# A change to a kernel

A Trainium2 kernel in Tile for eight cores. Each change is traced through the code before it is run; then its result is given, and at the end why.

## The inputs

From the reference program:

~~~python
kernel_name = 'mk_adaln_d1_jaxref_r4_0b277d'
~~~

The reference program's inputs, by name, type and shape, before any split over the cores:

~~~text
L0_attn_x: bfloat16 [2, 2048, 256]
L0_attn_W_q: bfloat16 [256, 256]
L0_attn_b_q: bfloat16 [256]
L0_attn_W_k: bfloat16 [256, 256]
L0_attn_b_k: bfloat16 [256]
L0_attn_W_v: bfloat16 [256, 256]
L0_attn_b_v: bfloat16 [256]
L0_attn_W_o: bfloat16 [256, 256]
L0_attn_b_o: bfloat16 [256]
L0_attn_W_s: bfloat16 [256, 256]
L0_ffn_router_w: bfloat16 [256, 8]
L0_ffn_router_b: bfloat16 [8]
L0_ffn_w1: bfloat16 [8, 256, 1024]
L0_ffn_b1: bfloat16 [8, 1024]
L0_ffn_w2: bfloat16 [8, 1024, 256]
L0_ffn_b2: bfloat16 [8, 256]
L0_c: bfloat16 [2, 256]
L0_wmod: bfloat16 [256, 1536]
~~~

## The kernel

This version passes the check below. Parts that the changes do not touch are left out, as marked.

~~~python
import concourse.bass as bass
import concourse.tile as tile
from concourse import mybir
from concourse.masks import make_identity
from concourse.libnrt import PhysicalAddress, get_dma_mask_from_physical, logical_to_physical_core_id
from concourse.kernels.custom_comms.mesh import tile_mesh_alltoall_device, tile_mesh_allgather_device
BF = mybir.dt.bfloat16
HF = mybir.dt.float16
F32 = mybir.dt.float32
I32 = mybir.dt.int32
U32 = mybir.dt.uint32
A = mybir.AluOpType
ACT = mybir.ActivationFunctionType
X = mybir.AxisListType.X
GRP = [list(range(8))]
CENTER = 4.0
OFF = 4.0
NS = 512
RN = 512 ** 0.5
WARM = 14
FORCE = 0.5
ROUNDS = 5
NP = 4
n4 = 4 // NP
def input_shard_spec():
    hd = ("core_b", "hbm")
    return {
        "L0_attn_W_s": (None, hd),
        "L0_attn_W_k": (None, hd),
        "L0_attn_W_v": (None, hd),
        "L0_attn_b_k": (hd,),
    }
def kernel(tc, ins, outs):
    nc = tc.nc
    out = outs[0]
    ins = {k: v[tuple(slice(None) for _ in v.shape)] for k, v in ins.items()}
    x = ins["L0_attn_x"]
    pid = nc.partition_id()
    bat = pid // 4
    st = tc.sbuf_pool(name="static", bufs=1)
    with st as st, nc.allow_non_contiguous_dma("small strided loads"), nc.allow_low_precision("bf16 compute"):
        body(tc, nc, ins, out, x, pid, bat, st)
def body(tc, nc, ins, out, x, pid, bat, st):
    V, S, G, T, SP = nc.vector, nc.scalar, nc.gpsimd, nc.tensor, nc.sync
    def tl(shape, dt, name):
        return st.tile(shape, dt, name=name)
# ... lines 47 to 54 left out
    S.dma_start(out=cTb[:, :, 0], in_=ins["L0_c"][bass.ds(bat, 1), :].rearrange("b (kt k) -> k (b kt)", k=128))
    cT = tl([128, 2, 2], BF, "cT")
    wmod = tl([128, 2, 1536], BF, "wmod")
# ... lines 58 to 62 left out
    S.dma_start(out=ws[:], in_=ins["L0_attn_W_s"].rearrange("(kt k) n -> k kt n", k=128))
    wk = tl([128, 2, 64], BF, "wk")
    G.dma_start(out=wk[:], in_=ins["L0_attn_W_k"].rearrange("(kt k) n -> k kt n", k=128))
# ... lines 66 to 74 left out
    ET = mybir.EngineType
# ... lines 76 to 79 left out
    identb = tl([128, 128], BF, "identb")
    G.tensor_copy(out=identb[:], in_=identf[:])
    identh = tl([128, 128], HF, "identh")
    G.tensor_copy(out=identh[:], in_=identf[:])
# ... lines 84 to 117 left out
    QT = tl([128, 4, 512], HF, "QT")
    KT = tl([128, 4, 512], HF, "KT")
# ... lines 120 to 123 left out
    recv = tl([128, 4, 8, 64], HF, "recv")
    modr = tl([128, 1024], F32, "modr")
    x1 = tl([128, 4, 256], F32, "x1")
    def silu(dst, src, shape, nm):
        e = tl(shape, F32, nm + "_e")
        S.activation(out=e[:], in_=src, func=ACT.Exp, scale=-1.0)
        V.tensor_scalar(out=e[:], in0=e[:], scalar1=1.0, scalar2=None, op0=A.add)
        V.reciprocal(out=e[:], in_=e[:])
        V.tensor_tensor(out=dst, in0=src, in1=e[:], op=A.mult)
    ap = tc.alloc_tile_pool(name="ap", bufs=1, space=bass.MemoryType.PSUM)
    asb = tc.alloc_tile_pool(name="asb", bufs=2)
    def ps2(name):
        return ap.tile([128, 2, 512], F32, name=name, tag="s", bufs=3)
    mp = [ap, 1]
    def misc(shape, dt, name):
        return mp[0].tile(shape, dt, name=name, tag="misc", bufs=mp[1])
    def accb(shape, dt, name):
        return ap.tile(shape, dt, name=name, tag="acc", bufs=1)
    pw = misc([128, 512], F32, "pw")
    def keep_warm(n):
        for _ in range(n):
            T.matmul(pw[:], lhsT=warm[:, 0:128], rhs=warm[:], start=True, stop=True)
    scb = tl([128, 2, 1], HF, "scb")
    sc2 = tl([128, 2, 2], HF, "sc2")
# ... lines 148 to 152 left out
    def bn(i):
        st6 = asb.tile([128, 4, 6], F32, name="st6")
        for jj in range(4):
            V.bn_stats(out=st6[:, jj, :], in_=x_sb[:, jj, i, :])
            yield
        for jj in range(4):
            V.bn_aggr(out=mv[:, i, jj, :], in_=st6[:, jj, :])
        yield
    def run(*gens):
        for g in gens:
            for _ in g:
                pass
    def nrsqrt(y, v, shape, nm, iters):
        t = asb.tile(shape, F32, name=nm + "t", tag=nm + "t")
        V.tensor_scalar(out=t[:].bitcast(I32), in0=v.bitcast(I32), scalar1=1, scalar2=None, op0=A.logical_shift_right)
        V.tensor_scalar(out=y.bitcast(I32), in0=t[:].bitcast(I32), scalar1=-1.0, scalar2=1597463007.0, op0=A.mult, op1=A.add)
        for _ in range(iters):
            V.scalar_tensor_tensor(out=t[:], in0=v, scalar=0.5, in1=y, op0=A.mult, op1=A.mult)
            V.tensor_tensor(out=t[:], in0=t[:], in1=y, op=A.mult)
            V.scalar_tensor_tensor(out=y, in0=t[:], scalar=-1.5, in1=y, op0=A.add, op1=A.mult)
    def rst(i, n):
        if i < 2:
            S.activation(out=rstd[:, i:i + n, :], in_=mv[:, i:i + n, :, 1], func=ACT.Sqrt, bias=epsb[:])
            yield
            V.reciprocal(out=rstd[:, i:i + n, :], in_=rstd[:, i:i + n, :])
        else:
            ve = asb.tile([128, n, 4], F32, name="ve4")
            V.tensor_scalar(out=ve[:], in0=mv[:, i:i + n, :, 1], scalar1=1e-5, scalar2=None, op0=A.add)
            nrsqrt(rstd[:, i:i + n, :], ve[:], [128, n, 4], "ln1", 2)
        V.scalar_tensor_tensor(out=nmr[:, i:i + n, :], in0=mv[:, i:i + n, :, 0], scalar=-1.0, in1=rstd[:, i:i + n, :], op0=A.mult, op1=A.mult)
        yield
    def xnorm(i, jj, eng):
        if eng is S:
            S.activation(out=xn[:, i, jj, :], in_=x_sb[:, jj, i, :], func=ACT.Identity, scale=rstd[:, i, jj:jj + 1], bias=nmr[:, i, jj:jj + 1])
        else:
            eng.tensor_scalar(out=xn[:, i, jj, :], in0=x_sb[:, jj, i, :], scalar1=mv[:, i, jj, 0:1], scalar2=rstd[:, i, jj:jj + 1], op0=A.subtract, op1=A.mult)
    def prep(i):
        run(bn(i), rst(i, 1))
        for jj in range(4):
            xnorm(i, jj, V)
    def qproj(i, pq):
        for kt in range(2):
            T.matmul(pq, lhsT=wqx[:, kt, :], rhs=hT[:, kt, i, :], start=kt == 0, stop=kt == 1)
            if kt == 0:
                yield
        qo = QT0[:, i, :].rearrange("p (s q j) -> p j s q", s=8, j=4)
        V.tensor_scalar(out=qo, in0=pq.rearrange("p (j s q) -> p j s q", s=8, j=4), scalar1=bqc[:], scalar2=None, op0=A.add)
    def kproj(i, pk):
        for kt in range(2):
            T.matmul(pk, lhsT=wkv[:, kt, 0:128], rhs=hT[:, kt, i, :], start=kt == 0, stop=kt == 1)
        S.activation(out=KT[:, i, :], in_=pk, func=ACT.Identity, bias=bkc[:])
    def vmm(i):
        pv = ps2("pv")
        pvv = pv[:].rearrange("p a (b c) -> p (a b) c", b=2)
        for jj in range(4):
            for kt in range(2):
                T.matmul(pvv[:, jj, 0:192], lhsT=hT[:, kt, i, jj * 128:(jj + 1) * 128], rhs=wkv[:, kt, :], start=kt == 0, stop=kt == 1)
        return pvv
    def vxevac(i, pvv):
        S.copy(out=Vx[:, 4 * i:4 * i + 4, :, 0:16], in_=pvv[:, :, 128:192].rearrange("p t (h d) -> p t h d", h=4))
    def qshift(i, getp):
        pz = getp([128, 512], F32, "pz")
        T.matmul(pz[:], lhsT=Mb[:], rhs=QT0[:, i, :], start=True, stop=True)
        P = asb.tile([128, 512], HF, name="P")
        V.scalar_tensor_tensor(out=P[:], in0=pz[:], scalar=1.0 / 64, in1=QT0[:, i, :], op0=A.mult, op1=A.mult)
        yield
        pe2 = getp([128, 4, 16], F32, "pe2")
        for qt in range(4):
            T.matmul(pe2[:, qt, 0:4], lhsT=P[:, qt * 128:(qt + 1) * 128], rhs=onesS[:], start=True, stop=True)
            T.matmul(pe2[:, qt, 4:12], lhsT=QT0[:, i, qt * 128:(qt + 1) * 128], rhs=kb8[:], start=True, stop=True)
        m16 = asb.tile([128, 4, 8], F32, name="m16")
        V.tensor_copy(out=m16[:], in_=pe2[:, :, 4:12])
        va = asb.tile([128, 4, 4], F32, name="va")
        V.tensor_tensor(out=va[:], in0=m16[:, :, 0:4], in1=m16[:, :, 0:4], op=A.mult)
        V.scalar_tensor_tensor(out=va[:], in0=pe2[:, :, 0:4], scalar=64.0, in1=va[:], op0=A.mult, op1=A.subtract)
        V.tensor_scalar(out=va[:], in0=va[:], scalar1=1e-12, scalar2=1e30, op0=A.max, op1=A.min)
        y = asb.tile([128, 4, 4], F32, name="y_")
        if i == 0:
            S.activation(out=y[:], in_=va[:], func=ACT.Sqrt)
        else:
            nrsqrt(y[:], va[:], [128, 4, 4], "sd", 1)
        V.scalar_tensor_tensor(out=m16[:, :, 0:4], in0=m16[:, :, 0:4], scalar=-OFF, in1=m16[:, :, 4:8], op0=A.add, op1=A.add)
        if i == 0:
            V.scalar_tensor_tensor(out=sh[:, :, :, 16], in0=y[:], scalar=-CENTER, in1=m16[:, :, 0:4], op0=A.mult, op1=A.subtract)
        else:
            V.scalar_tensor_tensor(out=y[:], in0=y[:], scalar=CENTER, in1=va[:], op0=A.mult, op1=A.mult)
            V.tensor_tensor(out=sh[:, :, :, 16], in0=y[:], in1=m16[:, :, 0:4], op=A.subtract)
        yield
        yield 0
        psh = getp([128, 512], F32, "psh")
        for qt in range(4):
            T.matmul(psh[:, qt * 128:(qt + 1) * 128], lhsT=sh[:, qt, :, :].rearrange("p h c -> p (h c)"), rhs=identh[:], start=True, stop=True)
        V.tensor_tensor(out=QT[:, i, :], in0=psh[:], in1=QT0[:, i, :], op=A.add)
    def kvfill(i):
        pt = misc([128, 2, 512], HF, "ptf")
        for jj in range(4):
            for kt in range(2):
                T.transpose(pt[:, kt, jj * 128:(jj + 1) * 128], xn[:, i, jj, kt * 128:(kt + 1) * 128], identh[:])
        for kt in range(2):
            V.tensor_scalar(out=hT[:, kt, i, :], in0=pt[:, kt, :], scalar1=sacol[:, 2 + kt:3 + kt], scalar2=sacol[:, kt:kt + 1], op0=A.mult, op1=A.add)
        yield
        pk = misc([128, 512], F32, "pkf")
        for kt in range(2):
            T.matmul(pk[:], lhsT=wkv[:, kt, 0:128], rhs=hT[:, kt, i, :], start=kt == 0, stop=kt == 1)
        V.tensor_scalar(out=KT[:, i, :], in0=pk[:], scalar1=bkc[:], scalar2=None, op0=A.add)
        yield
        pv = misc([128, 4, 64], F32, "pvf")
        for jj in range(4):
            for kt in range(2):
                T.matmul(pv[:, jj, :], lhsT=hT[:, kt, i, jj * 128:(jj + 1) * 128], rhs=wkv[:, kt, 128:192], start=kt == 0, stop=kt == 1)
        V.tensor_copy(out=Vx[:, 4 * i:4 * i + 4, :, 0:16], in_=pv[:].rearrange("p t (h d) -> p t h d", h=4))
        yield
    steps = [(i, kt) for i in range(4) for kt in range(16)]
    pes = {}
    accs = {}
    ahead = [0]
    def qk(t):
        while ahead[0] <= min(t, 127):
            s, hp = divmod(ahead[0], 2)
            ahead[0] += 1
            i, kt = steps[s]
            ps = ps2("ps")
            for hh in range(2):
                r = slice(64 * hp + 32 * hh, 64 * hp + 32 * hh + 32)
                T.matmul(ps[:, hh, :], lhsT=KT[r, kt // 4, (kt % 4) * 128:(kt % 4) * 128 + 128], rhs=QT[r, i, :], start=True, stop=True)
            pe = asb.tile([128, 2, 512], BF, name="pe", tag="pe", bufs=8)
            S.activation(out=pe[:], in_=ps[:], func=ACT.Exp)
            pes.setdefault(s, []).append(pe)
    wqT = tl([128, 2, 256], HF, "wqT")
    wqx = tl([128, 2, 128], HF, "wqx")
    bqc = tl([128, 1], F32, "bqc")
    bkc = tl([128, 1], F32, "bkc")
    wsf = [wsx[:, ct, :, :].rearrange("p h d -> p (h d)") for ct in range(2)]
    if True:
        keep_warm(WARM)
        run(bn(0))
        silu(scb[:], cTb[:], [128, 2, 1], "sb1")
        S.activation(out=nmr[0:1, 3, 0:1], in_=epsb[0:1, :], func=ACT.Sqrt)
        ptr = ps2("ptr")
        ptrb = ptr[:].rearrange("p a b -> p (a b)").bitcast(BF)[:, 0:512].rearrange("p (a b) -> p a b", a=2)
        for kt in range(2):
            for mt in range(2):
                T.transpose(ptrb[:, mt, kt * 128:(kt + 1) * 128], wq[:, kt, mt * 128:(mt + 1) * 128], identb[:])
        psm = accb([128, 4], F32, "psm")
        for m in range(4):
            for kt in range(2):
                T.matmul(psm[:, m:m + 1], lhsT=wmod[:, kt, m * 128:(m + 1) * 128], rhs=scb[:, kt, :], start=kt == 0, stop=kt == 1)
        G.tensor_copy(out=brow[:, :, 0:16], in_=bkr[:].rearrange("p (h d) -> p h d", h=4))
        G.tensor_copy(out=wsx[:, :, :, 0:16], in_=ws[:].rearrange("p k (h d) -> p k h d", h=4))
        G.tensor_copy(out=wkv[:, :, 0:128].rearrange("p k (h d) -> p k h d", h=4)[:, :, :, 0:16],
                      in_=wk[:].rearrange("p k (h d) -> p k h d", h=4))
        G.tensor_copy(out=wkv[:, :, 128:192], in_=wv[:])
# ... lines 305 to 310 left out
        for jj in range(4):
            xnorm(0, jj, S if jj % 2 else V)
        V.tensor_copy(out=sacol[:, 0:2], in_=psm[:, 0:2])
        V.tensor_scalar(out=sacol[:, 2:4], in0=psm[:, 2:4], scalar1=1.0, scalar2=None, op0=A.add)
        for kt in range(2):
            G.tensor_scalar(out=wkd[:, kt, :], in0=wkv[:, kt, 0:128], scalar1=sacol[:, 2 + kt:3 + kt], scalar2=RN, op0=A.mult, op1=A.mult)
        G.tensor_copy(out=sah[:], in_=sacol[:, 0:2])
        S.copy(out=wqT[:], in_=ptrb)
        keep_warm(2)
        pt0 = [ps2("pt0")[:, 0, 0:256].bitcast(HF), accb([128, 256], F32, "pt0")[:].bitcast(HF)]
        for kt in range(2):
# ... lines 322 to 326 left out
        S.activation(out=hT[:, 0, 0, :], in_=pt0[0], func=ACT.Identity, scale=sacol[:, 2:3], bias=sacol[:, 0:1])
        V.tensor_scalar(out=hT[:, 1, 0, :], in0=pt0[1], scalar1=sacol[:, 3:4], scalar2=sacol[:, 1:2], op0=A.mult, op1=A.add)
# ... lines 329 to 336 left out
        for kt in range(2):
            T.matmul(psw[0:1, 1, 128:256], lhsT=sah[:, kt:kt + 1], rhs=wkv[:, kt, 0:128], start=kt == 0, stop=kt == 1)
        S.mul(out=wqx[:], in_=psw[:, 0, 0:256].rearrange("p (a b) -> p a b", a=2), mul=0.25)
        S.mul(out=bqc[:], in_=psw[:, 1, 0:1], mul=0.25)
        V.tensor_scalar(out=pm[:], in0=pi[:], scalar1=31, scalar2=None, op0=A.bitwise_and)
        V.tensor_scalar(out=e16[:], in0=pm[:], scalar1=16.0, scalar2=None, op0=A.is_equal)
        V.tensor_tensor(out=bkc[:], in0=psw[:, 1, 1:2], in1=e16[:], op=A.add)
        V.tensor_scalar(out=kb8[:, 4:8], in0=maskB[:], scalar1=psw[:, 1, 1:2], scalar2=None, op0=A.mult)
        V.tensor_scalar(out=krow[:], in0=psw[0:1, 1, 128:256], scalar1=RN, scalar2=None, op0=A.mult)
# ... lines 346 to 350 left out
        S.copy(out=Kx[:, 0:4, :], in_=pv0[:, :, 0:128])
# ... lines 352 to 354 left out
        for kt in range(2):
            T.matmul(pm2[:, 0:128], lhsT=wkd[:, kt, :], rhs=wkd[:, kt, :], start=kt == 0, stop=False)
        T.matmul(pm2[:, 0:128], lhsT=krow[:], rhs=krow[:], start=False, stop=False)
        for t in range(nt):
            T.matmul(pm2[:, 0:128], lhsT=Kx[:, t, :], rhs=Kx[:, t, :], start=False, stop=t == nt - 1)
        T.matmul(pm2[:, 128:129], lhsT=krow[:], rhs=rone[:], start=True, stop=False)
        for t in range(nt):
            T.matmul(pm2[:, 128:129], lhsT=Kx[:, t, :], rhs=Vx[:, t, 0, 16:17], start=False, stop=t == nt - 1)
        V.tensor_tensor(out=Mb[:], in0=pm2[:, 0:128], in1=maskA[:], op=A.mult)
        V.tensor_scalar(out=kb8[:, 0:4], in0=maskB[:], scalar1=pm2[:, 128:129], scalar2=0.5 / NS, op0=A.mult, op1=A.mult)
        next(r1)
        xnorm(1, 1, G)
        xnorm(1, 3, G)
        g0 = qshift(0, lambda sh_, dt, nm: accb(sh_, dt, nm))
        next(g0)
        kproj(0, p0[:, 1, :])
        xnorm(1, 0, V)
        next(g0)
        keep_warm(5)
        xnorm(1, 2, V)
        run(g0)
        kv1 = kvfill(1)
        next(kv1)
        silu(sc2[:], cT[:], [128, 2, 2], "sb2")
        qk(2)
        next(kv1)
        prep(2)
        pg = tl([128, 1], I32, "pg")
        V.tensor_scalar(out=pg[:], in0=pi[:], scalar1=15, scalar2=None, op0=A.bitwise_and)
        gcol = tl([128, 1], F32, "gcol")
        V.tensor_scalar(out=gcol[:], in0=pg[:], scalar1=1.0, scalar2=None, op0=A.add)
        iof = tl([128, 128], F32, "iof")
        G.iota(iof[:], [[1, 128]], base=0, channel_multiplier=0, allow_small_or_imprecise_dtypes=True)
        ioh = tl([128, 128], HF, "ioh")
        G.tensor_copy(out=ioh[:], in_=iof[:])
        maskG = tl([128, 16], HF, "maskG")
        V.tensor_scalar(out=maskG[:], in0=iof[:, 1:17], scalar1=gcol[:], scalar2=None, op0=A.is_equal)
    manual.__exit__(None, None, None)
    SP.dma_start(out=wmod[:, :, 512:1536], in_=wmr[:, :, 512:1536])
    xresb = tl([128, 4, 256], BF, "xresb")
    for b in range(2):
        xo = x[b, :, :].rearrange("(s p i) d -> s p i d", s=8, i=4)
        SP.dma_start(out=xresb[64 * b:64 * b + 64, :, :], in_=xo[bass.ds(pid, 1), :, :, :].rearrange("o p i d -> (o p) i d"))
    allo = tl([128, NP, 8, n4 * 256], BF, "allo")
    wo = tl([128, 4, 256], BF, "wo")
    G.memset(wo[:], 0.0)
    for h in range(4):
        SP.dma_start(out=wo[32 * h:32 * h + 16, :, :], in_=ins["L0_attn_W_o"].rearrange("(g h d) n -> h d g n", g=4, h=4)[h, :, :, :])
    won = tl([128, 2, 256], BF, "won")
    SP.dma_start(out=won[:], in_=ins["L0_attn_W_o"].rearrange("(kt k) n -> k kt n", k=128))
    bvc = tl([128, 2], BF, "bvc")
    SP.dma_start(out=bvc[:], in_=ins["L0_attn_b_v"].rearrange("(kt k) -> k kt", k=128))
    bor = tl([1, 256], BF, "bor")
    SP.dma_start(out=bor[:], in_=ins["L0_attn_b_o"].unsqueeze(0))
    rw = tl([128, 2, 8], BF, "rw")
    SP.dma_start(out=rw[:], in_=ins["L0_ffn_router_w"].rearrange("(kt k) e -> k kt e", k=128))
    rwf = tl([128, 2, 8], F32, "rwf")
    rb = tl([1, 8], BF, "rb")
    SP.dma_start(out=rb[:], in_=ins["L0_ffn_router_b"].unsqueeze(0))
    rbf = tl([1, 8], F32, "rbf")
    G.tensor_copy(out=rwf[:], in_=rw[:])
    G.tensor_copy(out=rbf[:], in_=rb[:])
    b1r = tl([64, 128], BF, "b1r")
    SP.dma_start(out=b1r[:], in_=ins["L0_ffn_b1"].rearrange("e (m k) -> (e m) k", k=128))
    b2 = tl([128, 8, 256], BF, "b2")
    SP.dma_start(out=b2[:], in_=ins["L0_ffn_b2"].unsqueeze(0).to_broadcast([128, 8, 256]))
    w1 = tl([128, 8, 2, 1024], BF, "w1")
    w2 = tl([128, 8, 8, 256], BF, "w2")
    for e in range(8):
        SP.dma_start(out=w1[:, e, :, :], in_=ins["L0_ffn_w1"][e, :, :].rearrange("(kt k) f -> k kt f", k=128))
# ... lines 425 to 431 left out
    off = tl([128, 4, 8], F32, "off")
    oh = hT[:].rearrange("p k i (c t) -> p (k i c) t", c=4).rearrange("p (i e) t -> p i e t", i=4)
    ohT = xx[:, 0:2, :, :].rearrange("p a b d -> p (a b d)").rearrange("p (e i t) -> p e i t", e=8, i=4)
    xg = xx[:, 2, :, :].rearrange("p b d -> p (b d)").rearrange("p (k e t) -> p k e t", k=2, e=8)
    y = xx[:, 3, :, :]
    thrc8 = tl([128, 8], F32, "thrc8")
    def modstage():
        yield
        scx = tl([128, 2, 2, 64], HF, "scx")
        for b in range(2):
            for kt in range(2):
                V.tensor_copy(out=scx[:, kt, b, :], in_=sc2[:, b, kt:kt + 1].to_broadcast([128, 64]))
        for n in range(1, 3):
            pmd = misc([128, 512], F32, "pmd")
            for kt in range(2):
                T.matmul(pmd[:], lhsT=scx[:, kt, :, :].rearrange("p b t -> p (b t)"), rhs=wmod[:, kt, n * 512:(n + 1) * 512], start=kt == 0, stop=kt == 1)
                if kt == 0:
                    yield
            V.tensor_copy(out=modr[:, (n - 1) * 512:n * 512], in_=pmd[:])
            yield
        for idx in (0, 3):
            g = modr[:, idx * 256:(idx + 1) * 256]
            sgn = asb.tile([128, 256], F32, name="hn")
            G.tensor_scalar(out=sgn[:], in0=g, scalar1=0.0, scalar2=2.0, op0=A.is_ge, op1=A.mult)
            G.tensor_scalar(out=sgn[:], in0=sgn[:], scalar1=-1.0, scalar2=None, op0=A.add)
            G.tensor_tensor(out=g, in0=g, in1=sgn[:], op=A.mult)
            G.tensor_scalar(out=g, in0=g, scalar1=0.25, scalar2=None, op0=A.max)
            G.tensor_tensor(out=g, in0=g, in1=sgn[:], op=A.mult)
        G.tensor_scalar(out=modr[:, 512:768], in0=modr[:, 512:768], scalar1=1.0, scalar2=None, op0=A.add)
        pb = misc([128, 256], F32, "pb")
        for kt in range(2):
            T.matmul(pb[0:1, :], lhsT=bvc[:, kt:kt + 1], rhs=won[:, kt, :], start=kt == 0, stop=kt == 1)
        bo2 = tl([1, 256], BF, "bo2")
        V.tensor_tensor(out=bo2[:], in0=pb[0:1, :], in1=bor[:], op=A.add)
        SP.dma_start(out=wo[16:17, 0, :], in_=bo2[:])
        yield
    def routergen():
        pcol = misc([128, 2, 2, 2], F32, "pcol")
        for w, c0 in ((0, 768), (1, 1024)):
            for k2 in range(2):
                for kt in range(2):
                    T.matmul(pcol[:, w, k2, :], lhsT=wmod[:, kt, c0 + k2 * 128:c0 + k2 * 128 + 128], rhs=sc2[:, :, kt], start=kt == 0, stop=kt == 1)
        sbc = tl([128, 2, 2], F32, "sbc")
        V.tensor_copy(out=sbc[:], in_=pcol[:, 0, :, :])
        cbc = tl([128, 2, 2], F32, "cbc")
        V.tensor_scalar(out=cbc[:], in0=pcol[:, 1, :, :], scalar1=1.0, scalar2=None, op0=A.add)
        for kt in range(2):
            for b in range(2):
                V.tensor_scalar(out=rwc[:, kt, b, :], in0=rwf[:, kt, :], scalar1=cbc[:, kt, b:b + 1], scalar2=None, op0=A.mult)
        yield
        yield
        pk2 = misc([128, 2, 8], F32, "pk2")
        for b in range(2):
            r = slice(64 * b, 64 * b + 64)
            for kt in range(2):
                T.matmul(pk2[r, 0, :], lhsT=onesf[:, 0:64], rhs=rwc[:, kt, b, :], start=kt == 0, stop=kt == 1)
            yield
            for kt in range(2):
                T.matmul(pk2[r, 1, :], lhsT=sbc[:, kt, b:b + 1].to_broadcast([128, 64]), rhs=rwf[:, kt, :], start=kt == 0, stop=False)
            T.matmul(pk2[r, 1, :], lhsT=onesf[0:1, 0:64], rhs=rbf[:], start=False, stop=True)
            yield
        V.tensor_copy(out=cs[:], in_=pk2[:, 0, :])
        V.tensor_copy(out=kk[:], in_=pk2[:, 1, :])
        yield
    rwc = tl([128, 2, 2, 8], F32, "rwc")
    cs = tl([128, 8], F32, "cs")
    kk = tl([128, 8], F32, "kk")
    def b1gen():
        pb1 = misc([128, 64], BF, "pb1")
        T.transpose(pb1[:], b1r[:], identb[0:64, 0:64])
        V.tensor_copy(out=b1[:], in_=pb1[:])
        yield
    ga, sbm, cbm, gb = modr[:, 0:256], modr[:, 256:512], modr[:, 512:768], modr[:, 768:1024]
    def own(i, last=False, cand=False):
        pa = misc([128, 256], F32, "pa")
        for b in range(2):
            for hg in range(4):
                T.matmul(pa[64 * b:64 * b + 64, :], lhsT=recv[:, i, 4 * b + hg, :], rhs=wo[:, hg, :], start=hg == 0, stop=hg == 3)
        t1 = asb.tile([128, 256], F32, name="t1")
        V.tensor_tensor(out=t1[:], in0=pa[:], in1=ga, op=A.mult)
        V.tensor_tensor(out=x1[:, i, :], in0=t1[:], in1=xresb[:, i, :], op=A.add)
        st6 = asb.tile([128, 6], F32, name="st6b")
        V.bn_stats(out=st6[:], in_=x1[:, i, :])
        yield
        pht = misc([128, 2, 128], F32, "pht")
        for kt in range(2):
            T.transpose(pht[:, kt, :], x1[:, i, kt * 128:(kt + 1) * 128], identf[:])
        hnT = asb.tile([128, 2, 128], F32, name="hnT")
        if last:
            S.copy(out=hnT[:], in_=pht[:])
        else:
            V.tensor_copy(out=hnT[:], in_=pht[:])
        mv2 = asb.tile([128, 2], F32, name="mv2")
        V.bn_aggr(out=mv2[:], in_=st6[:])
        nmu = asb.tile([128, 1], F32, name="nmu")
        V.tensor_scalar(out=nmu[:], in0=mv2[:, 0:1], scalar1=-1.0, scalar2=None, op0=A.mult)
        rs2 = asb.tile([128, 1], F32, name="rs2")
        G.tensor_scalar(out=rs2[:], in0=mv2[:, 1:2], scalar1=1e-5, scalar2=None, op0=A.add)
        G.tensor_tensor(out=rs2[:], in0=rs2[:], in1=mhalf[:], op=A.pow)
        if last:
            nmr2 = asb.tile([128, 1], F32, name="nmr2")
            G.tensor_tensor(out=nmr2[:], in0=nmu[:], in1=rs2[:], op=A.mult)
        yield
        pl = misc([128, 8], F32, "pl")
        for b in range(2):
            for kt in range(2):
                T.matmul(pl[64 * b:64 * b + 64, :], lhsT=hnT[:, kt, 64 * b:64 * b + 64], rhs=rwc[:, kt, b, :], start=kt == 0, stop=kt == 1)
        lg = asb.tile([128, 8], F32, name="lg")
        V.scalar_tensor_tensor(out=lg[:], in0=cs[:], scalar=nmu[:], in1=pl[:], op0=A.mult, op1=A.add)
        V.scalar_tensor_tensor(out=lg[:], in0=lg[:], scalar=rs2[:], in1=kk[:], op0=A.mult, op1=A.add)
        mx = asb.tile([128, 1], F32, name="mx")
        V.tensor_reduce(out=mx[:], in_=lg[:], axis=X, op=A.max, negate=True)
        hn = asb.tile([128, 256], F32, name="hn")
        if last:
            S.activation(out=hn[:], in_=x1[:, i, :], func=ACT.Identity, scale=rs2[:], bias=nmr2[:])
        else:
            V.tensor_scalar(out=hn[:], in0=x1[:, i, :], scalar1=nmu[:], scalar2=rs2[:], op0=A.add, op1=A.mult)
        G.tensor_tensor(out=hn[:], in0=hn[:], in1=cbm, op=A.mult)
        G.tensor_tensor(out=h2[:, i, :], in0=hn[:], in1=sbm, op=A.add)
        yield
        if not last:
            yield 0
        ex = asb.tile([128, 8], F32, name="ex")
        se = asb.tile([128, 1], F32, name="se")
        S.activation(out=ex[:], in_=lg[:], func=ACT.Exp, bias=mx[:], accum_out=se[:])
        if cand:
            V.scalar_tensor_tensor(out=mc[:, i, :], in0=thrc8[:], scalar=se[:], in1=ex[:], op0=A.mult, op1=A.is_le)
        V.reciprocal(out=se[:], in_=se[:])
        if cand:
            V.tensor_scalar(out=off[:, i, :], in0=mc[:, i, :], scalar1=-1000.0, scalar2=1000.0, op0=A.mult, op1=A.add)
        exr = asb.tile([128, 8, 16], F32, name="exr")
        V.tensor_scalar(out=exr[:], in0=ex[:].unsqueeze(2).to_broadcast([128, 8, 16]), scalar1=se[:], scalar2=None, op0=A.mult)
# ... lines 564 to 578 left out
    def vrange():
        vm4 = asb.tile([128, 2, 4], F32, name="vm4")
        for i in range(4):
            vv = Vx[:, 4 * i:4 * i + 4, :, 0:16].rearrange("p t h d -> p (t h) d")
            V.tensor_reduce(out=vm4[:, 0, i:i + 1], in_=vv, axis=mybir.AxisListType.XY, op=A.max)
            V.tensor_reduce(out=vm4[:, 1, i:i + 1], in_=vv, axis=mybir.AxisListType.XY, op=A.min)
        vm = asb.tile([128, 2], F32, name="vm")
        V.tensor_reduce(out=vm[:, 0:1], in_=vm4[:, 0, :], axis=X, op=A.max)
        V.tensor_reduce(out=vm[:, 1:2], in_=vm4[:, 1, :], axis=X, op=A.min)
        V.tensor_scalar(out=okc[:, 8:9], in0=vm[:, 0:1], scalar1=300.0, scalar2=16.0, op0=A.is_le, op1=A.mult)
        V.tensor_scalar(out=okc[:, 9:10], in0=vm[:, 1:2], scalar1=-300.0, scalar2=16.0, op0=A.is_ge, op1=A.mult)
        yield
# ... lines 591 to 594 left out
    G.affine_select(out=tri[:], in_=tri[:], pattern=[[1, 128]], base=0, channel_multiplier=-1, compare_op=A.is_gt, fill=0.0)
    onesh = tl([128, 128], HF, "onesh")
    G.memset(onesh[:], 1.0)
    def search(lo, nt, rounds, nm="s", eng=None):
        V.memset(lo, 0.0)
        thr = tl([128, 1], F32, nm + "thr")
        V.tensor_scalar(out=thr[:], in0=gcol[:], scalar1=1.0 / 16, scalar2=None, op0=A.mult)
# ... lines 602 to 604 left out
        for rnd in range(rounds):
            step /= 16.0
            cmp_ = asb.tile([128, 512], BF, name="cmp_", bufs=1)
            cnt = asb.tile([128, 1], HF, name="cnt")
            scv = sc[:, 0:nt, :].rearrange("p i t -> p (i t)")
            if eng is S:
                S.activation(out=cmp_[:, 0:nt * 128], in_=scv, func=ACT.Sign, scale=-1.0, bias=thr[:], accum_out=cnt[:])
            else:
                V.tensor_scalar(out=cmp_[:, 0:nt * 128], in0=scv, scalar1=thr[:], scalar2=None, op0=A.is_ge, op1=A.add, accum_out=cnt[:])
            yield
            pc = misc([128, 16], F32, "pc")
            T.matmul(pc[:], lhsT=cnt[:].to_broadcast([128, 128]), rhs=maskG[:], start=True, stop=True)
            tb = asb.tile([128, 1], F32, name="tb")
            V.scalar_tensor_tensor(out=tb[:], in0=gcol[:], scalar=step / 16.0, in1=lo, op0=A.mult, op1=A.add)
            ge = asb.tile([128, 16], F32, name="ge")
            n = asb.tile([128, 1], F32, name="n")
            V.tensor_scalar(out=ge[:], in0=pc[:], scalar1=1024.0 * nt - 1024.0 if eng is S else 512.0, scalar2=None, op0=A.is_le if eng is S else A.is_ge, op1=A.add, accum_out=n[:])
            V.scalar_tensor_tensor(out=thr[:], in0=n[:], scalar=step, in1=tb[:], op0=A.mult, op1=A.add)
            V.scalar_tensor_tensor(out=lo, in0=n[:], scalar=step, in1=lo, op0=A.mult, op1=A.add)
            if eng is S:
                yield
    def normalize(i, acc):
        at = asb.tile([128, 16, 32], F32, name="at", bufs=1)
        V.transpose(out=at[:].rearrange("p k c -> p (k c)"), in_=acc[:])
        rl = asb.tile([128, 16], F32, name="rl")
        V.reciprocal(out=rl[:], in_=at[:, :, 16])
        jk = asb.tile([128, 16], F32, name="jk")
        V.tensor_scalar(out=jk[:], in0=at[:, :, 16], scalar1=1e-32, scalar2=None, op0=A.is_ge, op1=A.add, accum_out=okc[:, 2 * i:2 * i + 1])
        an = asb.tile([128, 16, 32], HF, name="an", bufs=1)
        V.tensor_tensor(out=an[:], in0=at[:], in1=rl[:].unsqueeze(2).to_broadcast([128, 16, 32]), op=A.mult)
        V.tensor_scalar(out=jk[:], in0=at[:, :, 16], scalar1=1e36, scalar2=None, op0=A.is_le, op1=A.add, accum_out=okc[:, 2 * i + 1:2 * i + 2])
        V.transpose(out=outn[:, i, :, :].rearrange("p s q -> p (s q)"), in_=an[:].rearrange("p k c -> p (k c)"))
    def av(s):
        i, kt = steps[s]
        if kt == 0:
            accs[i] = accb([128, 512], F32, "acc")
        pe = pes.pop(s)
        for h in range(4):
            T.matmul(accs[i][32 * h:32 * h + 32, :], lhsT=Vx[:, kt, h, :], rhs=pe[h // 2][:, h % 2, :], start=kt == 0, stop=kt == 15)
        if kt == 15:
            normalize(i, accs[i])
            tile_mesh_alltoall_device(tc, recv[:, i, :, :], outn[:, i, :, :], replica_groups=GRP)
    def qnext(i):
        pq = misc([128, 512], F32, "pqn")
        yield from qproj(i, pq[:])
        yield
        yield from qshift(i, misc)
        yield
    def first():
        m, a, b, c, q = modstage(), kvfill(2), kvfill(3), kv1, qnext(1)
        for n, g in enumerate((c, q, q, a, a, a, b, b, b, q, q)):
            r = next(g)
            if n == 3:
                prep(3)
            yield r
        yield from q
        yield from m
    from itertools import chain
    loc = tl([128, 1], F32, "loc")
    def candsearch():
        yield from search(loc[:], 3, 3, "c")
        V.tensor_scalar(out=loc[:], in0=loc[:], scalar1=1.0 - 2.0 ** -20, scalar2=None, op0=A.mult)
        tile_mesh_allgather_device(tc, thrc8[:].unsqueeze(2), loc[:], "R p f -> S p R f", replica_groups=GRP)
        yield
    fill = {0: chain(first(), b1gen(), qnext(2), routergen()), 26: chain(qnext(3), vrange()),
            27: own(0), 39: own(1), 52: own(2), 60: candsearch()}
    order = {mybir.EngineType.PE, mybir.EngineType.Activation, mybir.EngineType.Pool}
    with tc.manual_schedule(engines=order):
        active = []
        for s in range(64):
            qk(2 * s + 4)
            if s in fill:
                active.append(fill[s])
            if s == 63:
                for g in active:
                    for _ in g:
                        pass
            av(s)
            if s % 16 or not s:
                for g in list(active):
                    r = next(g, "end")
                    if r == "end":
                        active.remove(g)
                    elif r is None:
                        break
    def onehot(i, eng):
        pp = misc([128, 8], F32, "pp")
        T.matmul(pp[:], lhsT=tri[:], rhs=mc[:, i, :], start=True, stop=i == 0)
        for j in range(i):
            T.matmul(pp[:], lhsT=onesh[:], rhs=mc[:, j, :], start=False, stop=j == i - 1)
        posf = asb.tile([128, 8], F32, name="posf")
        V.tensor_tensor(out=posf[:], in0=pp[:], in1=off[:, i, :], op=A.add)
        for e in range(8):
            one = eng.tensor_scalar(out=oh[:, i, e, :], in0=ioh[:], scalar1=posf[:, e:e + 1], scalar2=None, op0=A.is_equal)
            if e == 0 and eng is G:
                tc.stamp_issue_order_token(one.ins, tc.last_collective.token)
    def cands(a, b):
        V.tensor_tensor(out=mc[:, a:b, :], in0=sco[:, a:b, :], in1=thrc8[:].unsqueeze(1).to_broadcast([128, b - a, 8]), op=A.is_ge)
        V.tensor_scalar(out=off[:, a:b, :], in0=mc[:, a:b, :], scalar1=-1000.0, scalar2=1000.0, op0=A.mult, op1=A.add)
    ap.release()
    tp = tc.alloc_tile_pool(name="tp", bufs=1, space=bass.MemoryType.PSUM)
    mp[:] = [tp, 2]
    def bank(shape, dt, name):
        return tp.tile(shape, dt, name=name, tag="bank", bufs=5)
    pgs = [[bank([128, 512], F32, "pgs") for _ in range(2)] for _ in range(2)]
    def gather(i, g):
        for kt in range(2):
            T.matmul(pgs[g][kt][:], lhsT=h2[:, i, kt * 128:(kt + 1) * 128], rhs=oh[:, i, 4 * g:4 * g + 4, :].rearrange("p e t -> p (e t)"), start=i == 0, stop=i == 3)
    def busy(n):
        pb = tp.tile([128, 512], F32, name="pb_", tag="py", bufs=1)
        for _ in range(n):
            T.matmul(pb[:], lhsT=warm[:, 0:128], rhs=warm[:], start=True, stop=True)
    def slots(i, early=False):
        ptt = tp.tile([128, 8, 128], HF, name="ptt", tag="py", bufs=1) if early else misc([128, 8, 128], HF, "ptt")
        for e in range(8):
            T.transpose(ptt[:, e, :], oh[:, i, e, :], identh[:])
        S.copy(out=ohT[:, :, i, :], in_=ptt[:])
    sch = tl([128, 4, 8, 2], HF, "sch")
    def halves(a, b, eng):
        eng.tensor_copy(out=sch[:, a:b, :, 0], in_=sco[:, a:b, :])
        eng.tensor_tensor(out=sch[:, a:b, :, 1], in0=sco[:, a:b, :], in1=sch[:, a:b, :, 0], op=A.subtract)
    def slotscores(k, tiles):
        for e in range(8):
            for i in tiles:
                T.matmul(Gs[:, k, e, :], lhsT=oh[:, i, e, :], rhs=sch[:, i, e, :], start=i == tiles[0], stop=i == tiles[-1])
    def xcopy(g, kt, eng):
        o, p = xg[:, kt, 4 * g:4 * g + 4, :], pgs[g][kt][:].rearrange("p (e t) -> p e t", e=4)
        if eng is S:
            S.copy(out=o, in_=p)
        else:
            V.tensor_copy(out=o, in_=p)
    with tc.manual_schedule(engines={mybir.EngineType.PE, mybir.EngineType.DVE, mybir.EngineType.Activation, mybir.EngineType.Pool}):
        o3 = own(3, True, True)
        srch = search(ls[:, 0:1], 4, ROUNDS, eng=S)
        halves(0, 3, G)
        busy(5)
        cands(0, 3)
        onehot(2, G)
        onehot(0, V)
        onehot(1, V)
        next(srch)
        busy(3)
        gather(0, 0)
        next(o3)
        gather(0, 1)
        gather(1, 0)
        gather(1, 1)
        next(o3)
        next(o3)
        gather(2, 0)
        gather(2, 1)
        next(o3)
        slots(0, True)
        onehot(3, V)
        next(o3)
        halves(3, 4, G)
        Gs = misc([128, 2, 8, 2], F32, "Gs")
        slotscores(0, (0, 1, 2))
        gather(3, 0)
        xcopy(0, 0, S)
        xcopy(0, 1, V)
        gather(3, 1)
        xcopy(1, 0, S)
        xcopy(1, 1, S)
        def alarms():
            pn = misc([128, 8], F32, "pn")
            for i in range(4):
                T.matmul(pn[:], lhsT=onesh[:], rhs=mc[:, i, :], start=i == 0, stop=i == 3)
            ovj = asb.tile([128, 10], F32, name="ovj")
            ov = asb.tile([128, 2], F32, name="ov")
            V.tensor_scalar(out=ovj[:, 0:8], in0=pn[:], scalar1=128.0, scalar2=None, op0=A.is_gt, op1=A.add, accum_out=ov[:, 0:1])
            V.tensor_scalar(out=ovj[:], in0=okc[:], scalar1=15.5, scalar2=None, op0=A.is_le, op1=A.add, accum_out=ov[:, 1:2])
            yield
            pal = misc([128, 2], F32, "pal")
            T.matmul(pal[:], lhsT=onesf[:], rhs=ov[:], start=True, stop=True)
            V.tensor_reduce(out=ls[:, 1:2], in_=pal[:], axis=X, op=A.add)
            yield
        alm = alarms()
        h1s = {}
        def hid(e, mid=lambda: None):
# ... lines 785 to 787 left out
            for m in range(8):
                if m == 4:
                    mid()
                for kt in range(2):
                    T.matmul(phs[m // 4][:, m % 4, :], lhsT=w1[:, e, kt, m * 128:(m + 1) * 128], rhs=xg[:, kt, e, :], start=kt == 0, stop=kt == 1)
            for m in (0, 4, 1, 5, 2, 6, 3, 7):
                bm = b1[:, e * 8 + m:e * 8 + m + 1]
                if m >= 4:
                    V.tensor_scalar(out=h1s[e][1][:, m - 4, :], in0=phs[m // 4][:, m % 4, :], scalar1=bm, scalar2=0.0, op0=A.add, op1=A.max)
                else:
                    S.activation(out=h1s[e][0][:, m, :], in_=phs[m // 4][:, m % 4, :], func=ACT.Relu, bias=bm)
        def outp(e):
            if e == 7:
                py = misc([128, 256], F32, "py7")
                for m in range(8):
                    T.matmul(py[:], lhsT=h1s[e][m // 4][:, m % 4, :], rhs=w2[:, e, m, :], start=m == 0, stop=m == 7)
                V.scalar_tensor_tensor(out=ysc[:, e, :], in0=py[:], scalar=gsb[:, e:e + 1], in1=y[:, e, :], op0=A.mult, op1=A.add)
                return
            py = tp.tile([128, 256], F32, name="py", tag="py", bufs=1)
            for m in range(8):
                T.matmul(py[:], lhsT=h1s[e][m // 4][:, m % 4, :], rhs=w2[:, e, m, :], start=m == 0, stop=m == 7)
            V.tensor_tensor(out=y[:, e, :], in0=py[:], in1=b2[:, e, :], op=A.add)
        fin = wmod[:, 1, 512:1536].rearrange("p (i d) -> p i d", i=4)
        ysc = wmod[:].rearrange("p a b -> p (a b)")[:, 0:2048].bitcast(HF).rearrange("p (e d) -> p e d", e=8)
        gsb = tl([128, 8], F32, "gsb")
        gsl = tl([128, 8], F32, "gsl")
        def scale(e, eng):
            if eng is S:
                S.activation(out=ysc[:, e, :], in_=y[:, e, :], func=ACT.Copy, scale=gsb[:, e:e + 1])
            else:
                eng.tensor_scalar(out=ysc[:, e, :], in0=y[:, e, :], scalar1=gsb[:, e:e + 1], scalar2=None, op0=A.mult)
        def gates():
            V.tensor_tensor(out=gsb[:], in0=gsl[:], in1=thr82[:, :, 0], op=A.is_ge)
            V.tensor_tensor(out=gsb[:], in0=gsb[:], in1=gsl[:], op=A.mult)
        G0 = 5
        searching = [True]
        def advance():
            if searching[0] and next(srch, "end") == "end":
                searching[0] = False
                tile_mesh_allgather_device(tc, thr82[:], ls[:], "R p f -> S p R f", replica_groups=GRP)
        def rnd():
            advance()
            advance()
# ... lines 831 to 833 left out
        V.tensor_reduce(out=gsl[:], in_=Gs[:].rearrange("p k e j -> p e k j"), axis=mybir.AxisListType.XY, op=A.add)
        for e in range(8):
# ... lines 836 to 840 left out
            if e in (1, 2):
                next(alm)
            if e == G0:
                gates()
# ... lines 845 to 847 left out
                scale(5, G)
            elif e == 6:
                for k in range(3):
                    scale(k, S)
                scale(e, V)
        alf = asb.tile([128, 1], F32, name="alf")
        V.tensor_reduce(out=alf[:], in_=thr82[:, :, 1], axis=X, op=A.max)
        ali = tl([128, 1], I32, "ali")
        V.tensor_scalar(out=ali[:], in0=alf[:], scalar1=FORCE, scalar2=None, op0=A.is_gt)
        for i in range(4):
# ... lines 858 to 860 left out
            t2 = asb.tile([128, 256], F32, name="t1")
            V.tensor_tensor(out=t2[:], in0=pf, in1=gb, op=A.mult)
            V.tensor_tensor(out=fin[:, i, :], in0=t2[:], in1=x1[:, i, :], op=A.add)
    def slow():
        mx4 = asb.tile([128, 2], F32, name="mx4")
        mq = tp.tile([128, 512], F32, name="mq", tag="py", bufs=1)
        for i in range(4):
            for h in range(4):
                r = slice(32 * h, 32 * h + 32)
                for qt in range(4):
                    for kb in range(4):
                        pm_ = bank([128, 512], F32, "pm_")
                        T.matmul(pm_[:], lhsT=QT0[r, i, qt * 128:(qt + 1) * 128], rhs=KT[r, kb, :], start=True, stop=True)
                        V.tensor_reduce(out=mx4[:, min(kb, 1):min(kb, 1) + 1], in_=pm_[:], axis=X, op=A.max)
                        if kb:
                            V.tensor_tensor(out=mx4[:, 0:1], in0=mx4[:, 0:1], in1=mx4[:, 1:2], op=A.max)
                    V.tensor_scalar(out=sh[:, qt, h, 16:17], in0=mx4[:, 0:1], scalar1=-1.0, scalar2=None, op0=A.mult)
            psh = misc([128, 512], F32, "psh")
            for qt in range(4):
                T.matmul(psh[:, qt * 128:(qt + 1) * 128], lhsT=sh[:, qt, :, :].rearrange("p h c -> p (h c)"), rhs=identh[:], start=True, stop=True)
            V.tensor_tensor(out=QT[:, i, :], in0=psh[:], in1=QT0[:, i, :], op=A.add)
            for kt in range(16):
                pe = [asb.tile([128, 2, 512], BF, name="pe", tag="pe", bufs=8) for _ in range(2)]
                for h in range(4):
                    r = slice(32 * h, 32 * h + 32)
                    ps = bank([128, 512], F32, "ps")
                    T.matmul(ps[:], lhsT=KT[r, kt // 4, (kt % 4) * 128:(kt % 4) * 128 + 128], rhs=QT[r, i, :], start=True, stop=True)
                    S.activation(out=pe[h // 2][:, h % 2, :], in_=ps[:], func=ACT.Exp)
                for h in range(4):
                    T.matmul(mq[32 * h:32 * h + 32, :], lhsT=Vx[:, kt, h, :], rhs=pe[h // 2][:, h % 2, :], start=kt == 0, stop=kt == 15)
            normalize(i, mq)
            tile_mesh_alltoall_device(tc, recv[:, i, :, :], outn[:, i, :, :], replica_groups=GRP)
            for _ in own(i, True):
                pass
        for _ in search(ls[:, 0:1], 4, ROUNDS, "q"):
            pass
        tile_mesh_allgather_device(tc, thr82[:], ls[:], "R p f -> S p R f", replica_groups=GRP)
        gt = asb.tile([128, 4, 8], F32, name="gt", bufs=1)
        V.tensor_tensor(out=gt[:], in0=sco[:], in1=thr82[:, :, 0].unsqueeze(1).to_broadcast([128, 4, 8]), op=A.is_ge)
        gtf = asb.tile([128, 4, 8], F32, name="gtf")
        V.tensor_tensor(out=gtf[:], in0=gt[:], in1=sco[:], op=A.mult)
# ... lines 902 to 905 left out
        for i in range(4):
            pht = misc([128, 2, 128], HF, "pht2")
            for kt in range(2):
                T.transpose(pht[:, kt, :], h2[:, i, kt * 128:(kt + 1) * 128], identh[:])
            V.tensor_copy(out=h2T, in_=pht[:])
            V.memset(acc_, 0.0)
            for e in range(8):
# ... lines 913 to 917 left out
                py = tp.tile([128, 256], F32, name="py", tag="py", bufs=1)
# ... lines 919 to 921 left out
                V.scalar_tensor_tensor(out=acc_, in0=t3, scalar=gtf[:, i, e:e + 1], in1=acc_, op0=A.mult, op1=A.add)
            V.tensor_tensor(out=acc_, in0=acc_, in1=gb, op=A.mult)
            V.tensor_tensor(out=fin[:, i, :], in0=acc_, in1=x1[:, i, :], op=A.add)
    def write(k):
        for b in range(2):
            ov = out[b, :, :].rearrange("(s p k i) d -> k p s (i d)", s=8, p=64, k=NP)
            (SP if b else S).dma_start(out=ov[k, :, :, :], in_=allo[64 * b:64 * b + 64, k, :, :])
    def deliver():
        with tc.collective(replica_groups=GRP, shared_outs=[allo[:]], sems=NP + 1) as cc:
# ... lines 931 to 959 left out
~~~

## The check

Each version is built for the chip and then run in the instruction-level simulator with its race detector on. The run must end, and the outputs must be finite and agree with the reference within bounds. A version can fail by a data race, a semaphore race, a deadlock, NaN or inf, wrong values, a read of memory that it has not written, or a refusal by the build. The simulator fills memory that was never written with NaN and refuses most reads of bytes that still belong to an earlier tile. Tile gives a tile its slot at its first write; tiles of one tag take their slots in the order in which the code first writes them, while other ready work may be reordered; a deadlock over slots is found when the kernel is built.

## Change 1, to the kernel above

~~~diff
--- before.py
+++ after.py
@@ -275,7 +275,7 @@
             for hh in range(2):
                 r = slice(64 * hp + 32 * hh, 64 * hp + 32 * hh + 32)
                 T.matmul(ps[:, hh, :], lhsT=KT[r, kt // 4, (kt % 4) * 128:(kt % 4) * 128 + 128], rhs=QT[r, i, :], start=True, stop=True)
-            pe = asb.tile([128, 2, 512], BF, name="pe", tag="pe", bufs=8)
+            pe = asb.tile([128, 2, 512], BF, name="pe", tag="pe", bufs=6)
             S.activation(out=pe[:], in_=ps[:], func=ACT.Exp)
             pes.setdefault(s, []).append(pe)
     wqT = tl([128, 2, 256], HF, "wqT")
@@ -400,6 +400,7 @@
     G.memset(wo[:], 0.0)
     for h in range(4):
         SP.dma_start(out=wo[32 * h:32 * h + 16, :, :], in_=ins["L0_attn_W_o"].rearrange("(g h d) n -> h d g n", g=4, h=4)[h, :, :, :])
+    wog = tl([128, 2, 4, 256], HF, "wog")
     won = tl([128, 2, 256], BF, "won")
     SP.dma_start(out=won[:], in_=ins["L0_attn_W_o"].rearrange("(kt k) n -> k kt n", k=128))
     bvc = tl([128, 2], BF, "bvc")
@@ -449,8 +450,14 @@
                     yield
             V.tensor_copy(out=modr[:, (n - 1) * 512:n * 512], in_=pmd[:])
             yield
-        for idx in (0, 3):
-            g = modr[:, idx * 256:(idx + 1) * 256]
+        pga = misc([128, 2, 256], F32, "pga")
+        for b in range(2):
+            for kt in range(2):
+                T.matmul(pga[:, b, :], lhsT=sc2[:, b, kt:kt + 1].to_broadcast([128, 128]), rhs=wmod[:, kt, 512:768], start=kt == 0, stop=kt == 1)
+        gaf = asb.tile([128, 16, 32], F32, name="at", bufs=1)[:].rearrange("p (b k) c -> p b (k c)", b=2)
+        V.tensor_copy(out=gaf, in_=pga[:])
+        yield
+        for g in (gaf[:, 0, :], gaf[:, 1, :], modr[:, 768:1024]):
             sgn = asb.tile([128, 256], F32, name="hn")
             G.tensor_scalar(out=sgn[:], in0=g, scalar1=0.0, scalar2=2.0, op0=A.is_ge, op1=A.mult)
             G.tensor_scalar(out=sgn[:], in0=sgn[:], scalar1=-1.0, scalar2=None, op0=A.add)
@@ -464,6 +471,9 @@
         bo2 = tl([1, 256], BF, "bo2")
         V.tensor_tensor(out=bo2[:], in0=pb[0:1, :], in1=bor[:], op=A.add)
         SP.dma_start(out=wo[16:17, 0, :], in_=bo2[:])
+        for b in range(2):
+            for hg in range(4):
+                G.tensor_tensor(out=wog[:, b, hg, :], in0=wo[:, hg, :], in1=gaf[:, b, :], op=A.mult)
         yield
     def routergen():
         pcol = misc([128, 2, 2, 2], F32, "pcol")
@@ -501,17 +511,19 @@
         T.transpose(pb1[:], b1r[:], identb[0:64, 0:64])
         V.tensor_copy(out=b1[:], in_=pb1[:])
         yield
-    ga, sbm, cbm, gb = modr[:, 0:256], modr[:, 256:512], modr[:, 512:768], modr[:, 768:1024]
+    sbm, cbm, gb = modr[:, 256:512], modr[:, 512:768], modr[:, 768:1024]
     def own(i, last=False, cand=False):
         pa = misc([128, 256], F32, "pa")
+        T.matmul(pa[:], lhsT=identb[:], rhs=xresb[:, i, :], start=True, stop=False)
         for b in range(2):
             for hg in range(4):
-                T.matmul(pa[64 * b:64 * b + 64, :], lhsT=recv[:, i, 4 * b + hg, :], rhs=wo[:, hg, :], start=hg == 0, stop=hg == 3)
-        t1 = asb.tile([128, 256], F32, name="t1")
-        V.tensor_tensor(out=t1[:], in0=pa[:], in1=ga, op=A.mult)
-        V.tensor_tensor(out=x1[:, i, :], in0=t1[:], in1=xresb[:, i, :], op=A.add)
+                T.matmul(pa[64 * b:64 * b + 64, :], lhsT=recv[:, i, 4 * b + hg, :], rhs=wog[:, b, hg, :], start=False, stop=hg == 3)
         st6 = asb.tile([128, 6], F32, name="st6b")
-        V.bn_stats(out=st6[:], in_=x1[:, i, :])
+        V.bn_stats(out=st6[:], in_=pa[:])
+        if last:
+            S.copy(out=x1[:, i, :], in_=pa[:])
+        else:
+            V.tensor_copy(out=x1[:, i, :], in_=pa[:])
         yield
         pht = misc([128, 2, 128], F32, "pht")
         for kt in range(2):
@@ -694,9 +706,14 @@
             T.matmul(pp[:], lhsT=onesh[:], rhs=mc[:, j, :], start=False, stop=j == i - 1)
         posf = asb.tile([128, 8], F32, name="posf")
         V.tensor_tensor(out=posf[:], in0=pp[:], in1=off[:, i, :], op=A.add)
+        if eng is V:
+            for k in range(0, 8, 4):
+                V.tensor_tensor(out=oh[:, i, k:k + 4, :], in0=ioh[:].unsqueeze(1).to_broadcast([128, 4, 128]),
+                                in1=posf[:, k:k + 4].unsqueeze(2).to_broadcast([128, 4, 128]), op=A.is_equal)
+            return
         for e in range(8):
             one = eng.tensor_scalar(out=oh[:, i, e, :], in0=ioh[:], scalar1=posf[:, e:e + 1], scalar2=None, op0=A.is_equal)
-            if e == 0 and eng is G:
+            if e == 0:
                 tc.stamp_issue_order_token(one.ins, tc.last_collective.token)
     def cands(a, b):
         V.tensor_tensor(out=mc[:, a:b, :], in0=sco[:, a:b, :], in1=thrc8[:].unsqueeze(1).to_broadcast([128, b - a, 8]), op=A.is_ge)
@@ -727,8 +744,8 @@
         for e in range(8):
             for i in tiles:
                 T.matmul(Gs[:, k, e, :], lhsT=oh[:, i, e, :], rhs=sch[:, i, e, :], start=i == tiles[0], stop=i == tiles[-1])
-    def xcopy(g, kt, eng):
-        o, p = xg[:, kt, 4 * g:4 * g + 4, :], pgs[g][kt][:].rearrange("p (e t) -> p e t", e=4)
+    def xcopy(g, kt, eng, a=0, n=4):
+        o, p = xg[:, kt, 4 * g + a:4 * g + a + n, :], pgs[g][kt][:].rearrange("p (e t) -> p e t", e=4)[:, a:a + n, :]
         if eng is S:
             S.copy(out=o, in_=p)
         else:
@@ -744,12 +761,12 @@
         onehot(1, V)
         next(srch)
         busy(3)
+        next(o3)
         gather(0, 0)
+        gather(0, 1)
         next(o3)
-        gather(0, 1)
         gather(1, 0)
         gather(1, 1)
-        next(o3)
         next(o3)
         gather(2, 0)
         gather(2, 1)
@@ -758,14 +775,16 @@
         onehot(3, V)
         next(o3)
         halves(3, 4, G)
+        gather(3, 0)
         Gs = misc([128, 2, 8, 2], F32, "Gs")
-        slotscores(0, (0, 1, 2))
-        gather(3, 0)
-        xcopy(0, 0, S)
-        xcopy(0, 1, V)
+        xcopy(0, 0, S, 0, 2)
+        xcopy(0, 1, V, 0, 2)
+        xcopy(0, 0, S, 2, 2)
+        xcopy(0, 1, V, 2, 2)
         gather(3, 1)
         xcopy(1, 0, S)
         xcopy(1, 1, S)
+        slotscores(0, (0, 1, 2))
         def alarms():
             pn = misc([128, 8], F32, "pn")
             for i in range(4):
@@ -880,7 +899,7 @@
                 T.matmul(psh[:, qt * 128:(qt + 1) * 128], lhsT=sh[:, qt, :, :].rearrange("p h c -> p (h c)"), rhs=identh[:], start=True, stop=True)
             V.tensor_tensor(out=QT[:, i, :], in0=psh[:], in1=QT0[:, i, :], op=A.add)
             for kt in range(16):
-                pe = [asb.tile([128, 2, 512], BF, name="pe", tag="pe", bufs=8) for _ in range(2)]
+                pe = [asb.tile([128, 2, 512], BF, name="pe", tag="pe", bufs=6) for _ in range(2)]
                 for h in range(4):
                     r = slice(32 * h, 32 * h + 32)
                     ps = bank([128, 512], F32, "ps")
~~~

### Trace

1. The diff, hunk by hunk.
 - `qk`: tag `pe` goes from 8 to 6 slots of [128,2,512] BF (2048 bytes per partition each).
 - `wog`: new static tile, [128,2,4,256] HF, 4096 bytes per partition.
 - `modstage`: new `pga` (tag `misc`, PSUM), new `gaf` on tag `at` (bufs=1), one extra `yield`, and a gate loop over `gaf` and `modr[:, 768:1024]`; later eight G multiplies into `wog`.
 - `own`: residual added by an identity matmul into `pa`; `wog` replaces `wo`; `bn_stats` reads PSUM; a copy writes `x1`.
 - `onehot`: two broadcast `is_equal` operations on V; the stamp condition loses `eng is G`.
 - `xcopy`: takes a sub-range of experts.
 - Late schedule: `next(o3)`, `gather`, `slotscores` and `xcopy` are reordered.
 - `slow`: `pe` has 6 slots.

2. `pe` with 6 slots. At trip s, `qk(2 * s + 4)` makes tiles up to index 2s+4, and `av(s)` consumes 2s and 2s+1. At s=0 indices 0..4 are live, five tiles. At s=30 they are 60..64, five. At s=63 the cap 127 leaves two. `slow` holds two per trip and lets four more be prepared. Six slots suffice. Space: 2 × 2048 bytes freed against 4096 for `wog`, a net of zero.

3. `gaf` shares the single slot `at` with `normalize`. Does a `normalize` fall between its first write and last read? The position of `modstage` in the loop must be counted. The loop does one `next` per trip while one generator is active, and none at s=16, 32, 48, by `if s % 16 or not s`.
 - `first()` has a tuple of 11, so s=0..10.
 - `qnext(1)` has six yields: one in `qproj`, one after it, three in `qshift` (the third is `yield 0`), one at the end. Four are in the tuple; the fifth is s=11 and the sixth s=12.
 - `modstage`: bare yield s=13; n=1 after kt=0 s=14; after the copy s=15; s=16 skipped; n=2 at s=17 and s=18; the new `pga`/`gaf` part s=19; gates, `pb`, `bo2`, `wog` s=20.
 `normalize(0)` is at s=15 and `normalize(1)` at s=31. The life of `gaf` lies between, so this tag closes.

4. `wog` before its first read. It is written by G at s=20 and read in `own(0)`, appended at s=27. The row `wo[16:17, 0, :]` comes by `SP.dma_start` from `bo2`, earlier in code than the G reads of `wo`, and Tile tracks that read-after-write. All eight [b, hg] blocks are written. Closed.

5. The extra `yield` shifts everything behind `modstage` in the same chain by one trip. Does any tile now interleave with another generator? Before the change, `pb` ran at s=19, `b1gen` at s=20, and the six yields of `qnext(2)` fell at s=21..26. The `yield 0` was at s=25, when nothing else was active, and the sixth, with `psh`, was at s=26; it yields None, so `break` kept the newly appended `qnext(3)` from starting. Now:
 - `b1gen` s=21.
 - `qnext(2)`: `qproj` kt=0 s=22; kt=1 and evacuation s=23; `P` s=24; `pe2` and `sh` s=25; `yield 0` s=26; `psh` s=27.

6. Trip s=26 in detail. `active.append(fill[s])` adds `chain(qnext(3), vrange())` before the generator loop. The first generator returns 0, which is neither `"end"` nor None, so the loop goes on to `qnext(3)`. That runs `pq = misc([128, 512], F32, "pqn")` and the kt=0 matmul with `start=True, stop=False`, then yields None. The tile `pqn` is now written and still needs its kt=1 matmul and the V evacuation into `QT0`.

7. Trip s=27. The first generator resumes after `yield 0` and executes `psh = getp([128, 512], F32, "psh")`, with `getp` being `misc`. In this phase `mp = [ap, 1]`, so tag `misc` has one slot. The `psh` matmuls need the slot that `pqn` occupies.

8. When does `pqn` finish? After s=27 the chain goes to `routergen`, with seven None yields, at s=28, 29, 30, 31, 33, 34, 35. Only at s=36 does the first chain end and `qnext(3)` resume with its kt=1 matmul. Its code position is far behind the `psh` matmul.

9. Could the scheduler move the kt=1 matmul forward? The loop stands in `tc.manual_schedule(engines=order)`, and `order` contains `mybir.EngineType.PE`, so PE keeps the written order. The `psh` matmul waits for the release of `pqn`; that release depends on the kt=1 matmul and the V evacuation; the kt=1 matmul stands behind `psh` on PE. This is a cycle. V's freedom cannot break it, since the evacuation needs the kt=1 product. Nor is there space elsewhere: three two-bank `s` tiles, one `misc` and one `acc` take all 8 PSUM banks; the Trainium skill on PSUM gives 8 banks of 2 KiB per partition.

10. Remaining places, briefly.
 - `pga` is 2 × 256 × 4 = 2048 bytes, one bank, and the copy stands before its yield.
 - In `pa`, the identity matmul with `start=True` covers all 128 partitions and 256 columns, and the later ones use `start=False`. The PSUM page of the Trainium skill says such matmuls accumulate where the bit is set, so the sum is right.
 - `bn_stats` has a single PSUM input, and G never reads `pa`.
 - `onehot` broadcasts both inputs to [128,4,128] and covers k=0..7; every printed call after `onehot(2, G)` is on V, and the stamp is still reached for G.
 - The two-expert `xcopy` pieces cover experts 0..3, and group 1 keeps the defaults.
 - `slotscores` follows the `onehot` writes and `halves`. Parts of `own`, `hid`, `search` and `deliver` are not printed, and nothing found rests on them.

11. Weighing. The arithmetic changes hold up where visible. The cycle over the one `misc` slot between `pqn` at s=26 and `psh` at s=27 follows from printed yield counts and the fixed PE order, so it is certain on every schedule and would be met when the kernel is built, before any value is computed. The forecast is a deadlock.

Verdict before the run: it deadlocks (chance of passing: 4 in 100).

### Result

The version deadlocked.

~~~text
concourse.bass_interp.DeadlockException: Deadlock detected!
Tile psh_1154 (needed by I-1155, InstMatmult from kernel.py::244) is waiting for a slot of tag 'misc' of pool 'ap' (bufs=1); all of that tag's slots are held by pqn_1138.
If the tiles on a line above must be live at the same time, raise bufs= for their tag or give some of them another tag.
Core 0, ins I-1156, InstMatmult from kernel.py::244 deadlocked waiting for instruction I-1155, InstMatmult from kernel.py::244 to start in instruction I-1156
Core 0, ins I-1157, InstMatmult from kernel.py::244 deadlocked waiting for instruction I-1156, InstMatmult from kernel.py::244 to start in instruction I-1157
Core 0, ins I-1159, InstTensorTensor from kernel.py::245 deadlocked waiting for instruction I-1155, InstMatmult from kernel.py::244 to complete in instruction I-1159
Core 0, ins I-1159, InstTensorTensor from kernel.py::245 deadlocked waiting for instruction I-1157, InstMatmult from kernel.py::244 to complete in instruction I-1159
Core 0, ins I-1159, InstTensorTensor from kernel.py::245 deadlocked waiting for instruction I-1158, Inst
~~~

## Trying a fix

Steps 5 to 9 found it: psh_1154 belongs to qnext(2) and pqn_1138 to qnext(3), and the bufs=1 slot is 'misc' of 'ap'. The extra yield after the gaf copy set it off. A repair can put psh back at s=26, before pqn.

~~~diff
--- before.py
+++ after.py
@@ -457,5 +457,4 @@
         gaf = asb.tile([128, 16, 32], F32, name="at", bufs=1)[:].rearrange("p (b k) c -> p b (k c)", b=2)
         V.tensor_copy(out=gaf, in_=pga[:])
-        yield
         for g in (gaf[:, 0, :], gaf[:, 1, :], modr[:, 768:1024]):
             sgn = asb.tile([128, 256], F32, name="hn")
~~~

The first chain again yields as often as in the passing version, so psh of qnext(2) is finished at s=26 and its None keeps qnext(3) from starting. Trip s=19 now writes pga and then pb on the one misc slot; the V copy that frees pga needs nothing later, so no cycle arises. The life of gaf still lies between normalize(0) and normalize(1), and no space is added. What remains is a fault that the deadlock hid in the reordered late schedule, which looks unlikely. Chance of passing: 87 in 100.

The patched version passed the check.

The run confirms that taking out the one `yield` clears the deadlock, and that no second fault hid behind it for this check; the patched version was not run on a chip. The patch cures the fault. It gives up only the pause between `pga` and the gate work, so on PE no `qk` matmul comes between the `pga` and `pb` matmuls. The `yield` after kt=0 in `qproj` still leaves `pq` open, and a later change that again moves the `yield 0` of `qnext(2)` to s=26 would expose it.

## Why change 1 failed

The rule comes from the printed code and the message: with one slot for a tag (`mp = [ap, 1]`) and PE's order fixed by `manual_schedule`, a tile must have all of its PE work, and any PE work that its readers wait for, written before the next tile of that tag begins its own.

Before the change the `yield 0` of `qnext(2)` fell at s=25, when no other generator was active, and the None after its `psh` ended trip s=26 before `qnext(3)` could open `pqn`.

On a chip. The build stops while the instructions are being ordered, so no program exists and nothing reaches a chip.

The trace in hindsight. Steps 5 to 9 decided it, and they hold. The recount agrees: seven yields of `modstage` at s=13, 14, 15, 17, 18, 19, 20, then `b1gen` at s=21, `qnext(2)` at s=22 to 27, and seven yields of `routergen` at s=28 to 31 and 33 to 35. The bank total of 3 × 2 + 1 + 1 = 8 also holds. The build failure left the views of step 10 on `pa`, `onehot` and `xcopy` open. The patched version keeps those lines and passes, which agrees with those views for this check.

To carry over. When a yield is added to a generator that is interleaved with others sharing a one-slot PSUM tag, recount which trip each non-breaking yield falls on, and check that no generator holds a tile with PE work still to come when another opens its next tile of that tag while PE order is fixed.
